# A change to a kernel

A Trainium2 kernel in raw Bass. Each change is traced through the code before it is run; then its result is given, and at the end why.

## The inputs

The reference program's inputs, by name, type and shape:

~~~text
L0_attn_x: float32 [4, 1024, 128]
L0_attn_W1: float32 [128, 256]
L0_attn_b1: float32 [256]
L0_attn_W2: float32 [128, 256]
L0_attn_b2: float32 [256]
L0_attn_conv_w: float32 [256, 4]
L0_attn_conv_b: float32 [256]
L0_attn_A_log: float32 [256, 16]
L0_attn_x_proj_w: float32 [256, 96]
L0_attn_dt_proj_w: float32 [64, 256]
L0_attn_dt_proj_b: float32 [256]
L0_attn_D_skip: float32 [256]
L0_attn_Wo: float32 [256, 128]
L0_attn_bo: float32 [128]
L0_ffn_router_w: float32 [8, 128]
L0_ffn_gate_w: float32 [8, 352, 128]
L0_ffn_up_w: float32 [8, 352, 128]
L0_ffn_down_w: float32 [8, 128, 352]
L0_c: float32 [4, 128]
L0_wmod: float32 [128, 768]
~~~

## The kernel

This version passes the check below. Parts that the changes do not touch are left out, as marked.

~~~python
from contextlib import ExitStack
import concourse.bass as bass
from concourse import mybir
fp32 = mybir.dt.float32
int32 = mybir.dt.int32
ALU = mybir.AluOpType
ACT = mybir.ActivationFunctionType
AX = mybir.AxisListType
ds = bass.ds
P = 128
BATCH, SEQ, HID = 4, 1024, 128
MLP, NSTATE, DTRANK, CONVK = 256, 16, 64, 4
EXPERTS, INTER, TOPK = 8, 352, 2
NTOK = BATCH * SEQ
HALVES = MLP // P
BANK = 512
CH = SEQ // P
SEG = SEQ // BANK
SEGS = NTOK // BANK
CS = BANK // P
STEPS = SEGS * NSTATE
LN_EPS = 1e-5
PROJ = DTRANK + 2 * NSTATE
GAPS = 2 * NSTATE
RING, S_SLOTS, DBU_BANKS, DA_SLOTS, C_GROUP, LAG = 6, 3, 3, 6, 4, 3
INNER = [(c * P, min(P, INTER - c * P)) for c in range(-(-INTER // P))]
NIN = len(INNER)
XS_SLOTS = 4
EARLY = BATCH - 1
REGION = NTOK
SPARE_TILES = EXPERTS - 1
FULL_TILES = EARLY * SEQ * TOPK // P - SPARE_TILES
OLD_TILES = EARLY * SEQ * TOPK // P + SPARE_TILES
TILES = NTOK * TOPK // P + SPARE_TILES
REST_TILES = TILES - FULL_TILES
SHARED_TILES, LAST_TILES = FULL_TILES, REST_TILES
KINDS = 2 * EXPERTS
MIX_STEPS = (64, 65, 67, 68, 70, 71)
ROW = HID + 8
# ... lines 40 to 50 left out
def adaln_kernel(nc, xT_d, w1_d, w2_d, wo_d, xproj_d, dtw_d, alog_d, conv_d, cols_d, bo_d, router_d,
# ... lines 52 to 54 left out
    results = nc.dram_tensor("results", (TOPK * NTOK + TILES * P, HID), fp32, kind="Internal").ap()
    ctx = ExitStack()
    with ctx:
# ... lines 58 to 68 left out
        w1c = sb("w1c", [P, CONVK, MLP])
# ... lines 70 to 73 left out
        A = sb("A", [P, HALVES, NSTATE])
# ... lines 75 to 77 left out
        corr_w = sb("corr_w", [32, MLP])
        late = sb("late", [32, CONVK])
        zhalf = sb("zhalf", [P, HALVES])
# ... lines 81 to 92 left out
        before = sb("before", [P, KINDS, KINDS])
        tile_i = sb("tile_i", [P, FULL_TILES], int32)
        tile_f = sb("tile_f", [P, FULL_TILES])
        place_i = sb("place_i", [P, TOPK * CH], int32)
        place_f = sb("place_f", [P, TOPK, CH])
# ... lines 98 to 104 left out
        HALO = CONVK - 1
        stage = [sb(f"stage{k}", [P, BANK]) for k in range(2)]
        xn = [sb(f"xn{k}", [P, BANK]) for k in range(2)]
        hT = [sb(f"hT{k}", [P, HALO + BANK]) for k in range(2)]
        FIRST, CHUNKS = SEG * CS, NTOK // P
        fbn = sb("fbn", [P, CHUNKS, 6])
        fstat = sb("fstat", [P, CHUNKS, 2])
        frs = sb("frs", [P, 5, CHUNKS])
# ... lines 113 to 120 left out
        BT = sb("BT", [P, 2, CS, NSTATE])
# ... lines 122 to 124 left out
        S = sb("S", [P, S_SLOTS, CS, MLP])
# ... lines 126 to 131 left out
        h2r = sb("h2r", [P, TOPK, CH, ROW])
        gateup_w = sb("gateup_w", [P, EXPERTS * 2 * INTER + NIN * P - INTER])
        SW = CS * EXPERTS
# ... lines 135 to 146 left out
        base = sb("base", [P, KINDS + 1])
        row_weight = sb("row_weight", [P, 2 * XS_SLOTS])
        pos = sb("pos", [P, TOPK, CH], int32)
# ... lines 150 to 155 left out
        w1 = ring_all[:, 2 * BANK:2 * BANK + MLP]
        convb = ring_all[:, 4 * BANK:4 * BANK + MLP * CONVK]
        down_w = soft[:, :, :, :].rearrange("p k a t -> p (k a t)").rearrange("p (c m) -> p c m", c=NIN)
        experts_w = gateup_w[:, 0:EXPERTS * 2 * INTER].rearrange("p (e k i) -> p e k i", e=EXPERTS, k=2)
        GATH_SLOTS = 24
        gath = ring_all[:, 0:GATH_SLOTS * TOPK * HID].rearrange("p (q j h) -> p q j h", j=TOPK, h=HID)
        def tiles_of(area, at, count, width=P):
            return area[:, at:at + count * width].rearrange("p (k h) -> p k h", k=count)
        front_all = uT[:, :, :].rearrange("p c m -> p (c m)")
        xs, xsT = tiles_of(front_all, 0, XS_SLOTS, ROW), tiles_of(front_all, (XS_SLOTS + 1) * P, 2)
        ob = tiles_of(xn[0], 0, XS_SLOTS)
# ... lines 167 to 169 left out
        psum = ctx.enter_context(nc.psum_tensor("psum", [P, 8 * BANK], fp32))
        def bank(i, n=1):
            return psum[:, i * BANK:(i + n) * BANK]
        PY = bank(0, 2)
        PYc = PY.rearrange("p (c m) -> p c m", c=CS)
        FB, FA, FT = bank(5), bank(6), bank(7)
        BANKS = {"FB": FB, "FA": FA, "FT": FT}
        def db(k, a):
# ... lines 178 to 183 stand in the diff
        def PG(k):
            return bank(2 + k % 2)
        def PU(k):
            return bank((4, 1)[k % 2])
        def PO(k):
            return bank((5, 0)[k % 2])[:, 0:P]
        PIECES = ["raw", "xn", "u0", "u1", "gate0", "gate1", "uT0", "uT1",
# ... lines 191 to 193 left out
        read = {n: sem(f"{n}_read") for n in PIECES}
# ... lines 195 to 197 left out
        setup = sem("setup")
        siluc_ready, mod_filled, mod_step, a_exp, corr_ready, corr_filled, const_ready = (
            sem(n) for n in ("siluc_ready", "mod_filled", "mod_step", "a_exp", "corr_ready", "corr_filled", "const_ready"))
        stat_filled, stat_read, fstat_ready, tstat_read, tstat_ready, halo_ready, gabo_added, dbias_filled = (
            sem(n) for n in ("stat_filled", "stat_read", "fstat_ready", "tstat_read", "tstat_ready", "halo_ready", "gabo_added",
                             "dbias_filled"))
        flog, fseed, fstep, frs_ready = ([sem(f"{n}{k}") for k in range(2)] for n in ("flog", "fseed", "fstep", "frs_ready"))
# ... lines 205 to 214 left out
        cleared = [sem(f"cleared{f}") for f in range(SEGS)]
# ... lines 216 to 223 left out
        results_loaded = [sem(f"results_loaded{k}") for k in range(GATH_SLOTS // CS)]
        mt_filled, mt_read, stored = (sem(n) for n in ("mt_filled", "mt_read", "stored"))
        ATTN_LOADS = 10
        FRONT = 10
# ... lines 228 to 232 left out
        CONSTS = 9
# ... lines 234 to 240 left out
        def places(gap, window):
            front = window + 2 if gap >= FRONT else window + 1
# ... lines 243 to 260 left out
        def _(sp):
# ... lines 262 to 285 left out
            def load_rows(group_):
                first = group_ * C_GROUP
                sp.wait_ge(c_stored, 16 * (first // NSTATE + 1))
                wait(sp, prod_ready, first - C_GROUP)
# ... lines 290 to 295 left out
            def clear(f, e):
                first, n = e * REGION + f * BANK, CS
                if e == EXPERTS:
                    first, n = EXPERTS * REGION, SPARE_TILES
                sp.dma_start(token_rows[first:first + n * P, :].rearrange("(k p) h -> p k h", p=P),
# ... lines 301 to 303 left out
            for s in range(SEGS):
                if s + 1 < SEGS:
# ... lines 306 to 310 left out
                if s == SEGS - 1:
                    clear(s, EXPERTS)
                    sp.wait_ge(delta_ready, SEGS * HALVES)
# ... lines 314 to 317 left out
                for group_ in range(s * per_seg + 2, (s + 1) * per_seg + 2):
                    if group_ < SEGS * per_seg:
# ... lines 320 to 322 left out
                if s + SEG + 2 < SEGS:
                    load_stage(s + SEG + 2)
            sp.wait_ge(read["dT1"], SEGS)
# ... lines 326 to 328 left out
            def load(t):
                row = sp.value_load(tile_row[0:1, ds(t, 1)], min_val=0, max_val=EXPERTS * REGION + (SPARE_TILES - 1) * P)
                wait(sp, xt_filled, t - XS_SLOTS + 1)
                wait(sp, places_read, 2 * (t - XS_SLOTS + 1))
                sp.dma_start(xs[:, t % XS_SLOTS, :], token_rows[ds(row, P), :]).then_inc(xs_loaded[t % XS_SLOTS], 16)
# ... lines 334 to 343 stand in the diff
            for t in range(TILES):
                if t == FULL_TILES:
                    sp.wait_ge(group[1], GROUP_STEPS[1])
                    for g in range(SEG):
                        sp.wait_ge(written[g], writes(BATCH))
# ... lines 349 to 355 left out
            for h in range(len(MIX_STEPS), SEGS):
                load_results(h)
        @block.gpsimd
        def _(pool):
            nc.gpsimd.memset(zeros[:, 0:HID], 0.0).then_inc(zeroed, 1)
            nc.gpsimd.memset(zeros[:, HID:], float(2 * (TOPK * NTOK + TILES * P))).then_inc(zeroed, 1)
            nc.gpsimd.memset(h2r[:, :, :, HID:], 0.0).then_inc(setup, 1)
            nc.gpsimd.memset(ident[:, :], 0.0).then_inc(setup, 1)
            nc.gpsimd.memset(below[:, :], 1.0).then_inc(setup, 1)
            nc.gpsimd.memset(before[:, :, :], 1.0).then_inc(setup, 1)
            nc.gpsimd.memset(ones[:, :], 1.0).then_inc(setup, 1)
# ... lines 367 to 373 stand in the diff
            nc.gpsimd.affine_select(out=ident[:, :], in_=ident[:, :], compare_op=ALU.not_equal, fill=1.0, base=0,
                                    pattern=[[-1, P]], channel_multiplier=1).then_inc(setup, 1)
            nc.gpsimd.affine_select(out=below[:, :], in_=below[:, :], compare_op=ALU.is_gt, fill=0.0, base=0,
                                    pattern=[[1, P]], channel_multiplier=-1).then_inc(setup, 1)
            nc.gpsimd.affine_select(out=before[:, :, :], in_=before[:, :, :], compare_op=ALU.is_gt, fill=0.0, base=0,
                                    pattern=[[1, KINDS], [-1, KINDS]], channel_multiplier=0).then_inc(setup, 1)
            nc.gpsimd.affine_select(out=late[:, :], in_=late[:, :], compare_op=ALU.is_gt, fill=0.0, base=HALO,
                                    pattern=[[-1, CONVK]], channel_multiplier=-1).then_inc(setup, 1)
            def scatter(f, c, j):
                g = f % SEG
                nc.gpsimd.indirect_dma_start(token_rows,
                                             bass.IndirectOffsetOnAxis(ap=pos[:, j, g * CS + c:g * CS + c + 1], axis=0),
                                             h2r[:, j, g * CS + c, :], None).then_inc(written[g], 16)
            def scatter_ready(f):
                b, g = divmod(f, SEG)
# ... lines 389 to 395 stand in the diff
                pool.wait_ge(places_ready, f + 1)
            def refine(v, rs, seeded, steps, base, done):
                seeded()
                nc.gpsimd.tensor_scalar(rs[1], v, LN_EPS, None, ALU.add).then_inc(steps, 1)
                pool.wait_ge(steps, base + 1)
                nc.gpsimd.tensor_tensor(rs[1], rs[1], rs[0], ALU.mult).then_inc(steps, 1)
                pool.wait_ge(steps, base + 2)
                nc.gpsimd.tensor_tensor(rs[1], rs[1], rs[0], ALU.mult).then_inc(steps, 1)
                pool.wait_ge(steps, base + 3)
                nc.gpsimd.tensor_scalar(rs[1], rs[1], -0.5, 1.5, ALU.mult, ALU.add).then_inc(steps, 1)
                pool.wait_ge(steps, base + 4)
                nc.gpsimd.tensor_tensor(rs[2], rs[1], rs[0], ALU.mult).then_inc(done, 1)
# ... lines 408 to 410 left out
            def add_bias(b):
                pool.wait_ge(stat_filled, SEG * (b + 1))
                nc.gpsimd.tensor_scalar(xT[:, b * SEQ:(b + 1) * SEQ], xT[:, b * SEQ:(b + 1) * SEQ], gabo[:, b:b + 1], None,
                                        ALU.add).then_inc(gabo_added, 1)
            def gap_work(gap, window):
                _, _, tail_ = places(gap, window)
                if window == -1 and gap == 5:
                    add_bias(0)
                if window == -1 and gap in (13, 14, 15):
                    add_bias(gap - 12)
                if window == -1 and gap == 19:
                    refine(fstat[:, FIRST:, 1], [frs[:, i, FIRST:] for i in (1, 2, 3)], lambda: pool.wait_ge(fseed[1], 1),
                           fstep[1], 0, fstep[1])
                    pool.wait_ge(fstep[1], 5)
                    nc.gpsimd.tensor_tensor(frs[:, 4, FIRST:], fstat[:, FIRST:, 0], frs[:, 3, FIRST:], ALU.mult).then_inc(fstep[1], 1)
                    pool.wait_ge(fstep[1], 6)
                    nc.gpsimd.tensor_scalar(frs[:, 4, FIRST:], frs[:, 4, FIRST:], -1.0, None, ALU.mult).then_inc(frs_ready[1], 1)
                if tail_ is not None and gap == 19:
                    tail_refine(tail_)
                f = routed(window)
# ... lines 431 to 434 left out
            def scale_in(k):
                s, n = divmod(k, NSTATE)
                own = pool_chunks(k)
                if own:
                    if n == 0:
                        pool.wait_ge(read["bt"], s + 1)
                        pool.wait_ge(read["dT1"], s + 1)
# ... lines 442 to 451 left out
            for k in range(STEPS):
# ... lines 453 to 456 left out
                if s % SEG == 0:
                    nc.gpsimd.tensor_copy(state[:, n, :], ring[:, k % RING, :, BANK - 1]).then_inc(kept, 1)
# ... lines 459 to 461 left out
                nc.gpsimd.tensor_tensor(ring[:, k % RING], ring[:, k % RING],
                                        Cb[:, group_ % 2, own, :].unsqueeze(1).to_broadcast([P, HALVES, BANK]),
# ... lines 464 to 466 left out
            for t in range(TILES):
                for f, first, step in ((EARLY_SEGS, 1, 2), (EARLY_SEGS + 1, 19, 2)):
                    i, rest = divmod(t - first, step)
                    if rest == 0 and 0 <= i < TOPK * CS:
                        if i == 0:
                            scatter_ready(f)
                        scatter(f, i // TOPK, i % TOPK)
                if t == 5:
                    tail_refine(SEGS - 1)
                pool.wait_ge(places_read, 2 * (t + 1))
                pool.wait_ge(o_read, t + 1)
                nc.gpsimd.indirect_dma_start(results,
# ... lines 479 to 482 left out
        def _(pe):
            def product(out, lhsT, rhs, start=True, stop=True):
                return nc.tensor.matmul(out, lhsT, rhs, start=start, stop=stop)
            def turn(out, block_in, start=True, first=0):
                at = slice(first, first + block_in.shape[0])
                return nc.tensor.matmul(out, block_in, ident[at, at],
                                        is_transpose=True, start=start, stop=True, skip_group_check=True)
            last_read = {"FA": None, "FB": None, "FT": None}
            def fill(name, where, count, work):
                if last_read[where]:
                    pe.wait_ge(*last_read[where])
                work(BANKS[where]).then_inc(filled[name], 1)
                last_read[where] = (read[name], count)
            def turns(name, where, count, area):
                def work(out):
                    for c in range(CS):
                        last = turn(out[:, c * P:(c + 1) * P], area[:, c * P:(c + 1) * P])
# ... lines 500 to 521 stand in the diff
                    tap(f, 1, gap - 23)
                if gap in (2, 5):
                    a = (gap - 2) // 3
                    fill(f"gate{a}", "FA", f + 1,
                         lambda out: product(out, w2[:, a * P:(a + 1) * P], hT[0][:, HALO:HALO + BANK]))
                if gap == 31:
                    pe.wait_ge(read["u1"], f + 1)
                    if last_read["FB"]:
                        pe.wait_ge(*last_read["FB"])
                    product(FB[0:PROJ, :], xproj[:, 0, :], u[:, f % 2, 0, :], True, False)
                if gap == 0:
                    product(FB[0:PROJ, :], xproj[:, 1, :], u[:, f % 2, 1, :], False, True).then_inc(filled["xproj"], 1)
                    last_read["FB"] = (read["xproj"], f + 1)
                if gap in (30, 1):
                    a = int(gap == 1)
                    turns(f"uT{a}", "FA", f + 1, u[:, f % 2, a, :])
            def project(gap, f):
                if gap in (3, 6):
                    a = (gap - 3) // 3
                    fill(f"dt{a}", "FB", f + 1,
                         lambda out: product(out, dtw[:, a * P:(a + 1) * P], xp[0:DTRANK, :]))
                if gap == 9:
                    def work(out):
                        for c in range(CS):
                            last = turn(out[:, c * NSTATE:(c + 1) * NSTATE], xp[DTRANK:DTRANK + NSTATE, c * P:(c + 1) * P],
                                        first=DTRANK)
                        return last
                    fill("bt", "FB", f + 1, work)
                    last_read["FB"] = (delta_ready, HALVES * (f + 1))
                if gap in (24, 26):
                    a = (gap - 24) // 2
                    turns(f"dT{a}", "FB", f + 1, delta[:, f % 2, a, :])
            def tail(gap, f):
                if gap in (8, 10):
# ... lines 556 to 558 left out
                    def work(out):
                        for c in range(CS):
                            last = turn(out[:, c * P:(c + 1) * P], ysb[:, c, a * P:(a + 1) * P])
                        return last
                    fill(f"yT{a}", "FT", f + 1, work)
                if gap == 12:
                    pe.wait_ge(read["yT1"], f + 1)
                    product(FT, wo[:, 0, :], yg[:, 0, :], True, False)
                if gap == 13:
                    product(FT, wo[:, 1, :], yg[:, 1, :], False, True).then_inc(filled["wo"], 1)
                    last_read["FT"] = (read["wo"], f + 1)
                if gap == 15:
                    turns("x1T", "FT", CS * (f + 1), xT[:, cut(f)])
                if gap == 24:
                    turns("hn", "FT", f + 1, xn[1])
                if gap == 27:
                    turns("rows", "FT", f + 1, hT[1][:, HALO:HALO + BANK])
                if gap == 29:
                    def work(out):
                        for c in range(CS):
                            last = product(out[:, c * EXPERTS:(c + 1) * EXPERTS], hT[1][:, HALO + c * P:HALO + (c + 1) * P],
                                           router[:, :])
                        return last
                    fill("logit", "FT", f + 1, work)
            def prefix(f, where):
                width = SW + EXPERTS
                pe.wait_ge(chosen_ready, f + 1)
                def work(out):
                    product(out[:, 0:width], below[:, :], both[:, SW:SW + width], True, False)
                    for j in range(1, CS + 1):
                        at = SW - j * EXPERTS
                        last = product(out[:, 0:width], ones[:, :], both[:, at:at + width], False, j == CS)
                    return last
                fill("prefix", where, f + 1, work)
# ... lines 593 to 598 stand in the diff
                    prefix(call, "FA" if window < SEGS else "FT")
                if inner_ is not None:
                    project(gap, inner_)
                if front_ is not None:
                    front(gap, front_)
            def turn_in(k, a):
# ... lines 605 to 609 left out
                for c in range(CS):
                    if s < SEGS - 1:
                        last = turn(db(k, a)[:, c * P:(c + 1) * P], S[:, k % S_SLOTS, c, a * P:(a + 1) * P])
                    else:
                        last = product(db(k, a)[:, c * P:(c + 1) * P], duT[:, s % 2, c, a * P:(a + 1) * P],
                                       S[:, k % S_SLOTS, c, 0:P])
                last.then_inc(turned_in, 1)
            def add_state(k, a):
                pe.wait_ge(prod_ready, k + 1)
                for c in range(CS):
                    last = turn(PYc[:, c, a * P:(a + 1) * P], ring[:, k % RING, a, c * P:(c + 1) * P], start=False)
                last.then_inc(summed, 1)
# ... lines 622 to 632 left out
            for k in range(6):
                last = product(bank(4)[:, k * BATCH:(k + 1) * BATCH], wmod[:, k, :], siluc[:, :])
            last.then_inc(mod_filled, 1)
            pe.wait_ge(setup, SETUP)
            def raw_turns(f):
                pe.wait_ge(loaded_x[f // SEG], 16)
                if f == SEG + 2:
                    pe.wait_ge(mod_step, MOD_STEPS)
                wait(pe, stat_read, CS * (f - 2) if f >= SEG + 3 else 0)
                for c in range(CS):
                    last = turn(stat_bank(f)[:, c * P:(c + 1) * P], xT[:, f * BANK + c * P:f * BANK + (c + 1) * P])
                last.then_inc(stat_filled, 1)
            for f in range(SEG):
                raw_turns(f)
            pe.wait_ge(corr_ready, HALVES)
            for a in range(HALVES):
                last = turn(FB[0:32, a * P:(a + 1) * P], corr_in[:, a, :])
            last.then_inc(corr_filled, 1)
            pe.wait_ge(mod_step, MOD_STEPS)
            for a in range(HALVES):
                product(FT[:, a * P:(a + 1) * P], ones[:, :], Ddiag[:, a, :])
# ... lines 654 to 667 stand in the diff
                s, n = divmod(k, NSTATE)
                for a in range(HALVES):
                    if k + 1 < STEPS:
                        turn_in(k + 1, a)
                    if n < LAG:
                        if s > 0:
# ... lines 674 to 683 left out
            for gap in range(TAIL_GAP):
                gap_work(gap, SEGS)
            def beside(i):
                gap = TAIL_GAP + i
                gap_work(gap % GAPS, SEGS + gap // GAPS)
            pe.wait_ge(loaded["gateup"], 32)
            pe.wait_ge(group[0], GROUP_STEPS[0])
            def gate_up(k, par):
# ... lines 692 to 694 left out
                for c in range(NIN):
                    last = product(PG(par)[:, c * P:(c + 1) * P], both_w[:, par % 2, c * P:(c + 1) * P], xsT[:, par % 2, :])
                last.then_inc(g_filled, 1)
                wait(pe, inner_ready, k - 1)
                if k == 1:
                    pe.wait_ge(y_out, SEGS)
                for c in range(NIN):
                    last = product(PU(par)[:, c * P:(c + 1) * P], both_w[:, par % 2, INTER + c * P:INTER + (c + 1) * P], xsT[:, par % 2, :])
                last.then_inc(u_filled, 1)
            def down(k, par, e):
                if k == 0:
                    pe.wait_ge(loaded["down"], 16 * NIN)
                pe.wait_ge(inner_ready, k + 1)
                wait(pe, o_read, k - 1)
                for c, (i0, w) in enumerate(INNER):
                    last = product(PO(par), innerT[0:w, par % 2, c * P:(c + 1) * P],
                                   down_w[0:w, c, ds(e * HID, HID)], c == 0, c == NIN - 1)
# ... lines 712 to 718 stand in the diff
                    wait(pe, mt_read, h)
                for c in range(CS):
                    for j in range(TOPK):
                        last = turn(PMX(h)[:, c * P:(c + 1) * P], gath[:, at * CS + c, j, :], start=j == 0)
                last.then_inc(mt_filled, 1)
            def tile(k, par, rnd):
                if k == FULL_TILES:
                    pe.wait_ge(group[1], GROUP_STEPS[1])
                if k + 1 < TILES:
# ... lines 728 to 731 left out
                    turn(PX, xs[:, slot, 0:HID]).then_inc(xt_filled, 1)
# ... lines 733 to 737 left out
            turn(PX, xs[:, 0, 0:HID]).then_inc(xt_filled, 1)
            tile_schedule(pe, tile, beside, combine, 0)
        @block.scalar
        def _(act):
            def modulate(name, where, f, k):
                b = f // SEG
                act.wait_ge(filled[name], f + 1)
                nc.scalar.activation(hT[k][:, HALO:HALO + BANK], BANKS[where], ACT.Identity, scale=mod[:, 3 * k + 1, b:b + 1],
                                     bias=mod[:, 3 * k, b:b + 1]).then_inc(read[name], 1)
            def front(gap, f):
                if gap == 16:
                    wait(act, filled["gate1"], f)
# ... lines 750 to 756 stand in the diff
                    act.wait_ge(frs_ready[int(f >= SEG)], 1)
                    wait(act, filled["xn"], f)
                    source = FA if f >= SEG else stat_bank(f)
                    for c in range(CS):
                        at = slice(f * CS + c, f * CS + c + 1)
                        nc.scalar.activation(xn[0][:, c * P:(c + 1) * P], source[:, c * P:(c + 1) * P], ACT.Identity,
                                             scale=frs[:, 3, at], bias=frs[:, 4, at]).then_inc(read["raw"], 1)
# ... lines 764 to 770 stand in the diff
                    act.wait_ge(filled[f"gate{a}"], f + 1)
                    wait(act, read[f"yT{a}"], f - 2)
                    nc.scalar.activation(gate[:, f % 3, a, :], FA, ACT.Tanh, scale=0.5, bias=b2half[:, a:a + 1]
                                         ).then_inc(read[f"gate{a}"], 1)
                if gap == 2:
                    act.wait_ge(filled["xproj"], f + 1)
                    wait(act, c_stored, 16 * f)
                    nc.scalar.activation(xp[:, :], FB[0:PROJ, :], ACT.Identity, bias=xbias[:, 0:1]).then_inc(read["xproj"], 1)
            def project(gap, f):
                if gap == 12:
                    act.wait_ge(filled["bt"], f + 1)
                    wait(act, scaled_pool, pool_scaled((f - 1) * NSTATE - 1))
                    nc.scalar.copy(BT[:, f % 2].rearrange("p c n -> p (c n)"), FB[:, 0:CS * NSTATE]).then_inc(read["bt"], 1)
                if gap in (5, 8):
# ... lines 785 to 787 left out
                    nc.scalar.activation(ev[:, a, :], FB, ACT.Abs, bias=cols[:, 3, a:a + 1]).then_inc(av_ready, 1)
                    nc.scalar.activation(rv[:, a, :], FB, ACT.Relu, bias=cols[:, 3, a:a + 1]).then_inc(read[f"dt{a}"], 1)
                if gap in (9, 10):
                    a = gap - 9
                    act.wait_ge(av_ready, f * HALVES + a + 1)
                    nc.scalar.activation(ev[:, a, :], ev[:, a, :], ACT.Exp, scale=-1.0).then_inc(e_ready, 1)
                if gap == 18:
                    act.wait_ge(e_ready, (f + 1) * HALVES)
                    nc.scalar.activation(lw[:, :, :], ev[:, :, :], ACT.Ln, bias=1.0).then_inc(lw_ready, 1)
                if gap in (12, 21):
                    a = int(gap == 21)
                    act.wait_ge(read["bt"], f + 1)
                    wait(act, delta_ready, f * HALVES + a)
                    nc.scalar.activation(FB, ev[:, a, :], ACT.Identity, bias=1.0).then_inc(w_ready, 1)
            def tail(gap, f):
                if gap == 18:
                    act.wait_ge(tstat_ready, CS * (f + 1))
                    nc.scalar.activation(trs[:, 0, :], tstat[:, :, 1], ACT.Ln, bias=eps[:, 0:1]).then_inc(tlog, 1)
                if gap == 19:
                    act.wait_ge(tlog, f + 1)
                    nc.scalar.activation(trs[:, 1, :], trs[:, 0, :], ACT.Exp, scale=-0.5).then_inc(tseed, 1)
                if gap == 26:
                    modulate("hn", "FT", f, 1)
                if gap == 28:
# ... lines 812 to 814 left out
                    nc.scalar.copy(h2r[:, :, g * CS:(g + 1) * CS, 0:HID],
                                   FT.rearrange("p (c h) -> p c h", c=CS).unsqueeze(1).to_broadcast([P, TOPK, CS, HID])
                                   ).then_inc(read["rows"], 1)
            def front_seeds(k, step):
                part = slice(0, FIRST) if k == 0 else slice(FIRST, CHUNKS)
                if step == 0:
                    act.wait_ge(fstat_ready, (FIRST, CHUNKS)[k])
                    nc.scalar.activation(frs[:, 0, part], fstat[:, part, 1], ACT.Ln, bias=eps[:, 0:1]).then_inc(flog[k], 1)
                else:
                    act.wait_ge(flog[k], 1)
                    nc.scalar.activation(frs[:, 1, part], frs[:, 0, part], ACT.Exp, scale=-0.5).then_inc(fseed[k], 1)
            def routing(gap, f):
                if gap == 0:
                    act.wait_ge(route, f * ROUTE_STEPS + 2)
                    nc.scalar.activation(FT[:, 2 * SW:3 * SW], FT[:, SW:2 * SW], ACT.Exp).then_inc(prob_exp, 1)
            def gap_work(gap, window):
                front_, inner_, tail_ = places(gap, window)
                if 0 <= window - 2 < SEGS:
                    routing(gap, window - 2)
                if inner_ is not None:
                    project(gap, inner_)
                if tail_ is not None:
# ... lines 837 to 842 stand in the diff
                s, n = divmod(k, NSTATE)
                if n == 0:
                    act.wait_ge(read["bt"], s + 1)
                    act.wait_ge(read["dT1"], s + 1)
                wait(act, turned_in, HALVES * (k - S_SLOTS + 1))
                for c in range(CS - pool_chunks(k)):
                    if s < SEGS - 1:
                        nc.scalar.activation(S[:, k % S_SLOTS, c, :], duT[:, s % 2, c, :], ACT.Identity,
                                             scale=BT[:, s % 2, c, n:n + 1]).then_inc(scaled_act, 1)
                    else:
                        nc.scalar.activation(S[:, k % S_SLOTS, c, 0:P], ident[:, :], ACT.Identity,
                                             scale=BT[:, s % 2, c, n:n + 1]).then_inc(scaled_act, 1)
            def decay(k, a):
# ... lines 856 to 859 left out
                nc.scalar.activation(dA[:, (k * HALVES + a) % DA_SLOTS, :], delta[:, s % 2, a, :], ACT.Exp,
                                     scale=A[:, a, n:n + 1]).then_inc(da_ready, 1)
            act.wait_ge(loaded["c"], 48)
            nc.scalar.activation(siluc[:, :], cT[:, :], ACT.Silu).then_inc(siluc_ready, 1)
            act.wait_ge(mod_step, 2)
            for step in range(2):
                front_seeds(0, step)
# ... lines 867 to 877 stand in the diff
                    decay(k, a)
            for k in range(STEPS):
                s, n = divmod(k, NSTATE)
                if k + 2 < STEPS:
                    scale_in(k + 2)
# ... lines 883 to 886 left out
            for gap in range(TAIL_GAP):
                gap_work(gap, SEGS)
            def beside(i):
                gap = TAIL_GAP + i
                gap_work(gap % GAPS, SEGS + gap // GAPS)
# ... lines 892 to 908 left out
            def combine(h):
                act.wait_ge(mt_read, h + 1)
                cut_ = slice(h * BANK, (h + 1) * BANK)
                act.dma_start(outT_d[:, cut_], xT[:, cut_]).then_inc(stored, 16)
# ... lines 913 to 915 left out
        def _(dve):
            V = nc.vector
            def normalise(f):
                for c in range(CS):
                    V.tensor_scalar(xn[1][:, c * P:(c + 1) * P], FT[:, c * P:(c + 1) * P], tstat[:, c, 0:1], trs[:, 3, c:c + 1],
                                    ALU.subtract, ALU.mult).then_inc(read["x1T"], 1)
            def front(gap, f):
                if gap in (31, 2):
                    a = int(gap == 2)
                    dve.wait_ge(filled[f"uT{a}"], f + 1)
                    V.tensor_scalar(uT[:, :, a * P:(a + 1) * P], FA.rearrange("p (c d) -> p c d", c=CS), 1.0, None, ALU.add
                                    ).then_inc(read[f"uT{a}"], 1)
# ... lines 928 to 991 left out
            def routing(gap, f):
                b, g = divmod(f, SEG)
                cut_ = slice(g * CS, (g + 1) * CS)
# ... lines 995 to 1147 left out
            def gap_work(gap, window):
                front_, inner_, tail_ = places(gap, window)
# ... lines 1150 to 1174 left out
            V.memset(mean_w[:, :], 1.0 / HID).then_inc(mod_step, 1)
            V.memset(eps[:, :], LN_EPS).then_inc(mod_step, 1)
            V.memset(both[:, :], 0.0).then_inc(mod_step, 1)
            V.memset(corr_in[:, :, :], 0.0).then_inc(mod_step, 1)
            dve.wait_ge(setup, SETUP)
            V.tensor_copy(tile_f[:, :], tile_i[:, :]).then_inc(mod_step, 1)
            V.tensor_scalar(tile_128[:, :], tile_i[:, :], float(P), None, ALU.mult).then_inc(mod_step, 1)
            V.tensor_scalar(tile_127[:, :], tile_i[:, 0:NTOK // P], float(P), float(P - 1), ALU.mult, ALU.add).then_inc(mod_step, 1)
            V.memset(region_1[:, :], float(REGION)).then_inc(mod_step, 1)
            for k in range(0, KINDS, EXPERTS):
                V.tensor_scalar(region_f[:, k:k + EXPERTS], tile_i[:, 0:EXPERTS], float(REGION), None, ALU.mult).then_inc(mod_step, 1)
            V.tensor_scalar(starts[:, :], tile_i[:, 0:EXPERTS], float(REGION), None, ALU.mult).then_inc(mod_step, 1)
            V.tensor_copy(place_f[:, :, :], place_i[:, :].rearrange("p (j c) -> p j c", j=TOPK)).then_inc(mod_step, 1)
# ... lines 1188 to 1195 left out
            V.tensor_scalar(mod[:, 1:5:3, :], mod[:, 1:5:3, :], 1.0, None, ALU.add).then_inc(mod_step, 1)
# ... lines 1197 to 1199 left out
            V.scalar_tensor_tensor(gates, gates, -1.0, modt[:, :, :], ALU.add, ALU.mult).then_inc(mod_step, 1)
# ... lines 1201 to 1203 left out
            def raw_stats(f):
                dve.wait_ge(stat_filled, f + 1)
                for c in range(CS):
                    V.bn_stats(fbn[:, f * CS + c, :], stat_bank(f)[:, c * P:(c + 1) * P]).then_inc(stat_read, 1)
                for c in range(CS):
                    dve.wait_ge(stat_read, f * CS + c + 1)
                    V.bn_aggr(fstat[:, f * CS + c, :], fbn[:, f * CS + c, :]).then_inc(fstat_ready, 1)
            for f in range(SEG):
                raw_stats(f)
            dve.wait_ge(loaded["attn"], 16 * ATTN_LOADS)
            for a in range(HALVES):
                V.tensor_scalar(Ddiag[:, a, :], ident[:, :], cols[:, 4, a:a + 1], None, ALU.mult).then_inc(mod_step, 1)
            V.tensor_scalar(b2half[:, :], cols[:, 1, :], 0.5, None, ALU.mult).then_inc(mod_step, 1)
            V.tensor_scalar(xproj[:, :, :], xproj[:, :, :], 0.5, None, ALU.mult).then_inc(mod_step, 1)
            V.tensor_scalar(falling[:, :], tile_i[:, 0:EXPERTS], -1.0, float(EXPERTS), ALU.mult, ALU.add).then_inc(mod_step, 1)
            dve.wait_ge(mod_step, MOD_STEPS)
            for a in range(HALVES):
# ... lines 1221 to 1226 stand in the diff
            V.tensor_tensor(zhalf[:, :], zhalf[:, :], cols[:, 0, :], ALU.mult).then_inc(const_ready, 1)
            dve.wait_ge(const_ready, 3)
            V.tensor_tensor(zhalf[:, :], zhalf[:, :], cols[:, 2, :], ALU.add).then_inc(const_ready, 1)
            dve.wait_ge(const_ready, 4)
            V.tensor_scalar(zhalf[:, :], zhalf[:, :], 0.5, None, ALU.mult).then_inc(const_ready, 1)
            dve.wait_ge(corr_filled, 1)
            V.tensor_copy(corr_w[:, :], FB[0:32, 0:MLP]).then_inc(const_ready, 1)
            dve.wait_ge(a_exp, 1)
            V.tensor_scalar(A[:, :, :], A[:, :, :], -1.0, None, ALU.mult).then_inc(const_ready, 1)
# ... lines 1236 to 1259 stand in the diff
                scan(k, 0)
                gap_work(2 * n, s)
                scan(k, 1)
                gap_work(2 * n + 1, s)
            for gap in range(TAIL_GAP):
                gap_work(gap, SEGS)
            def beside(i):
                gap = TAIL_GAP + i
                gap_work(gap % GAPS, SEGS + gap // GAPS)
            def turned(k, par):
# ... lines 1270 to 1273 left out
                at = k % (2 * XS_SLOTS)
                dve.wait_ge(xs_loaded[slot], 16 * (rnd + 1))
                wait(dve, given[slot], 16 * (rnd - 1))
                V.tensor_copy(row_weight[:, at:at + 1], xs[:, slot, HID + 1:HID + 2]).then_inc(places_read, 1)
                V.tensor_tensor(result_at[:, at:at + 1], xs[:, slot, HID:HID + 1], aside[:, k:k + 1], ALU.min
                                ).then_inc(places_read, 1)
            def tile(k, par, rnd):
                if k + 1 < TILES:
                    turned(k + 1, par + 1)
                if 0 <= k - 2 < TILES:
# ... lines 1284 to 1286 left out
                    at = (k - 2) % (2 * XS_SLOTS)
                    dve.wait_ge(places_read, 2 * (k - 1))
                    V.tensor_scalar(ob[:, slot, :], PO(par), row_weight[:, at:at + 1], None, ALU.mult).then_inc(o_read, 1)
# ... lines 1290 to 1295 left out
            def combine(h):
                cut_ = slice(h * BANK, (h + 1) * BANK)
# ... lines 1298 to 1302 left out
def kernel(**inputs):
# ... lines 1304 to 1308 left out
    at, ff = "L0_attn_", "L0_ffn_"
# ... lines 1310 to 1325 left out
    token_tables, result_tables = (
        [nc.dram_tensor(f"{name}{k}", (n, HID), mb.dt.float32, kind="Internal").ap() for k, n in enumerate(sizes)]
# ... lines 1328 to 1332 left out
~~~

## The check

Each version is built for the chip and then run in the instruction-level simulator with its race detector on. The run must end, and the outputs must be finite and agree with the reference within bounds. A version can fail by a data race, a semaphore race, a deadlock, NaN or inf, wrong values, a read of memory that it has not written, or a refusal by the build. The simulator fills memory that was never written with NaN and refuses most reads of bytes that still belong to an earlier tile.

## Change 1, to the kernel above

~~~diff
--- before.py
+++ after.py
@@ -178,6 +178,10 @@
             return bank(2 + (k * HALVES + a) % DBU_BANKS)
         def stat_bank(f):
             return bank(f if f < SEG else 2 + (f - SEG) % 3)
+        def xn_bank(f):
+            return "FT" if f == 1 else "FA"
+        def u_bank(f, a):
+            return "FT" if f == 1 and a == 1 else "FA"
         PX, PM = bank(6)[:, 0:P], bank(7)
         def PMX(h):
             return bank(6) if h == BATCH * SEG - 1 else PM
@@ -334,10 +338,10 @@
             def load_results(h):
                 at = h % (GATH_SLOTS // CS)
                 wait(sp, mt_filled, h - GATH_SLOTS // CS + 1)
-                for j in range(TOPK):
-                    first = j * NTOK + h * BANK
-                    sp.dma_start(gath[:, at * CS:(at + 1) * CS, j, :],
-                                 results[first:first + BANK, :].rearrange("(c p) h -> p c h", p=P)).then_inc(results_loaded[at], 16)
+                first = h * TOPK * BANK
+                sp.dma_start(gath[:, at * CS:(at + 1) * CS, :, :].rearrange("p c j h -> p (c j h)"),
+                             results[first:first + TOPK * BANK, :].rearrange("(p r) h -> p (r h)", p=P)
+                             ).then_inc(results_loaded[at], 16)
             def results_given(tiles):
                 for k in range(XS_SLOTS):
                     sp.wait_ge(given[k], 16 * len(range(k, tiles, XS_SLOTS)))
@@ -367,7 +371,8 @@
             nc.gpsimd.memset(late[:, :], 1.0).then_inc(setup, 1)
             nc.gpsimd.memset(gateup_w[:, EXPERTS * 2 * INTER:], 0.0).then_inc(setup, 1)
             nc.gpsimd.iota(tile_i[:, :], pattern=[[1, FULL_TILES]], base=0, channel_multiplier=0).then_inc(setup, 1)
-            nc.gpsimd.iota(place_i[:, :], pattern=[[NTOK, TOPK], [P, CH]], base=0, channel_multiplier=1).then_inc(setup, 1)
+            nc.gpsimd.iota(place_i[:, :], pattern=[[1, TOPK], [TOPK * BANK, SEG], [TOPK, CS]], base=0,
+                                channel_multiplier=TOPK * CS).then_inc(setup, 1)
             nc.gpsimd.iota(aside_i[:, :], pattern=[[P, TILES]], base=TOPK * NTOK, channel_multiplier=1).then_inc(setup, 1)
             nc.gpsimd.iota(lane_i[:, :], pattern=[[1, 1]], base=0, channel_multiplier=1).then_inc(setup, 1)
             pool.wait_ge(setup, 11)
@@ -389,7 +394,7 @@
                 cut_ = slice(g * CS, (g + 1) * CS)
                 wait(pool, written[g], writes(b))
                 pool.wait_ge(read["rows"], f + 1)
-                nc.gpsimd.tensor_scalar(h2r[:, :, cut_, HID], place_f[:, :, cut_], float(b * SEQ), None, ALU.add
+                nc.gpsimd.tensor_scalar(h2r[:, :, cut_, HID], place_f[:, :, cut_], float(b * TOPK * SEQ), None, ALU.add
                                         ).then_inc(places_ready, 1)
                 pool.wait_ge(cleared[f], 16 * (EXPERTS + (f == SEGS - 1)))
                 pool.wait_ge(read["prefix"], f + 1)
@@ -500,22 +505,25 @@
                     return last
                 fill(name, where, count, work)
             def tap(f, a, k):
+                where = u_bank(f, a)
                 if k == 0:
-                    pe.wait_ge(*last_read["FA"])
-                last = product(FA, w1c[:, k, a * P:(a + 1) * P], hT[0][:, k:k + BANK], k == 0, k == CONVK - 1)
+                    pe.wait_ge(read["xn"], f + 1)
+                    if last_read[where]:
+                        pe.wait_ge(*last_read[where])
+                last = product(BANKS[where], w1c[:, k, a * P:(a + 1) * P], hT[0][:, k:k + BANK], k == 0, k == CONVK - 1)
                 if k == CONVK - 1:
                     if f % SEG == 0:
-                        last = nc.tensor.matmul(FA[:, 0:CONVK], corr_w[:, a * P:(a + 1) * P], late[:, :],
+                        last = nc.tensor.matmul(BANKS[where][:, 0:CONVK], corr_w[:, a * P:(a + 1) * P], late[:, :],
                                                 start=False, stop=True, skip_group_check=True)
                     last.then_inc(filled[f"u{a}"], 1)
-                    last_read["FA"] = (read[f"u{a}"], f + 1)
+                    last_read[where] = (read[f"u{a}"], f + 1)
             def front(gap, f):
                 if gap == 10 and f >= SEG:
                     pe.wait_ge(staged[f % 2], 16 * (f // 2))
                     turns("raw", "FA", CS * (f + 1), stage[f % 2])
                 if gap == 14:
                     pe.wait_ge(read["raw"], CS * (f + 1))
-                    turns("xn", "FA", f + 1, xn[0])
+                    turns("xn", xn_bank(f), f + 1, xn[0])
                 if 17 <= gap < 21:
                     tap(f, 0, gap - 17)
                 if 23 <= gap < 27:
@@ -593,6 +601,8 @@
             def gap_work(gap, window):
                 front_, inner_, tail_ = places(gap, window)
                 call = routed(window)
+                if window == -1 and 14 <= gap < 27:
+                    front_ = None
                 if tail_ is not None:
                     tail(gap, tail_)
                 if call is not None and gap == 7:
@@ -654,14 +664,22 @@
             for a in range(HALVES):
                 last = product(FT[0:PROJ, MLP:MLP + 1], xproj[:, a, :], ones[:, 0:1], a == 0, a == HALVES - 1)
             last.then_inc(dbias_filled, 1)
-            pe.wait_ge(const_ready, CONSTS)
             pe.wait_ge(loaded["attn"], 16 * ATTN_LOADS)
             for window in (-2, -1):
                 for gap in range(GAPS):
+                    if (window, gap) == (-2, 17):
+                        pe.wait_ge(const_ready, CONSTS)
                     gap_work(gap, window)
-                    if window == -1 and gap in (6, 10):
-                        for f in range(SEG, SEG + 3) if gap == 6 else range(SEG + 3, SEGS):
+                    if (window, gap) == (-2, 21):
+                        for f in range(SEG, SEG + 3):
                             raw_turns(f)
+                    if (window, gap) == (-2, 26):
+                        front(14, 1)
+                    if (window, gap) == (-1, 9):
+                        for f in range(SEG + 3, SEGS):
+                            raw_turns(f)
+                        for beside_ in (17, 18, 19, 20, 23, 24, 25, 26):
+                            front(beside_, 1)
             for a in range(HALVES):
                 turn_in(0, a)
             for k in range(STEPS):
@@ -712,7 +730,7 @@
                 last.then_inc(o_filled, 1)
             def combine(h):
                 at = h % (GATH_SLOTS // CS)
-                pe.wait_ge(results_loaded[at], 16 * TOPK * (h // (GATH_SLOTS // CS) + 1))
+                pe.wait_ge(results_loaded[at], 16 * (h // (GATH_SLOTS // CS) + 1))
                 if h == BATCH * SEG - 1:
                     pe.wait_ge(xt_read, TILES)
                 else:
@@ -750,7 +768,7 @@
                     old = zeros[:, 0:HALO] if f % SEG == 0 else hT[0][:, BANK:HALO + BANK]
                     nc.scalar.copy(hT[0][:, 0:HALO], old).then_inc(halo_ready, 1)
                     act.wait_ge(halo_ready, f + 1)
-                    modulate("xn", "FA", f, 0)
+                    modulate("xn", xn_bank(f), f, 0)
                 if gap == 13:
                     if f >= SEG:
                         act.wait_ge(filled["raw"], f - SEG + 1)
@@ -764,7 +782,7 @@
                 if gap in (22, 28):
                     a = int(gap == 28)
                     act.wait_ge(filled[f"u{a}"], f + 1)
-                    nc.scalar.activation(u[:, f % 2, a, :], FA, ACT.Tanh, scale=0.5, bias=zhalf[:, a:a + 1]
+                    nc.scalar.activation(u[:, f % 2, a, :], BANKS[u_bank(f, a)], ACT.Tanh, scale=0.5, bias=zhalf[:, a:a + 1]
                                          ).then_inc(read[f"u{a}"], 1)
                 if gap in (4, 7):
                     a = int(gap == 7)
@@ -837,6 +855,8 @@
                     tail(gap, tail_)
                 if window == -1 and gap in (18, 19):
                     front_seeds(1, gap - 18)
+                if window == -1 and gap in (13, 16):
+                    front_ = None
                 if front_ is not None:
                     front(gap, front_)
             def scale_in(k):
@@ -867,11 +887,16 @@
             act.wait_ge(loaded["attn"], 16 * ATTN_LOADS)
             nc.scalar.activation(A[:, :, :], A[:, :, :], ACT.Exp).then_inc(a_exp, 1)
             act.wait_ge(mod_step, MOD_STEPS)
-            act.wait_ge(const_ready, CONSTS)
             act.wait_ge(zeroed, 2)
             for window in (-2, -1):
                 for gap in range(GAPS):
+                    if (window, gap) == (-2, 22):
+                        act.wait_ge(const_ready, CONSTS)
                     gap_work(gap, window)
+                    if (window, gap) == (-2, 22):
+                        front(13, 1)
+                    if (window, gap) == (-1, 8):
+                        front(16, 1)
             for k in (0, 1):
                 scale_in(k)
                 for a in range(HALVES):
@@ -1221,6 +1246,18 @@
                 V.tensor_scalar(corr_in[:, a, 0:CONVK], conv[:, a, :], cols[:, 0, a:a + 1], -1.0, ALU.mult, ALU.mult
                                 ).then_inc(corr_ready, 1)
             V.reduce_sum(zhalf[:, :], conv[:, :, :], AX.X).then_inc(const_ready, 1)
+            rs = [frs[:, i, 0:FIRST] for i in (1, 2, 3)]
+            dve.wait_ge(fseed[0], 1)
+            V.scalar_tensor_tensor(rs[1], fstat[:, 0:FIRST, 1], LN_EPS, rs[0], ALU.add, ALU.mult).then_inc(fstep[0], 1)
+            dve.wait_ge(fstep[0], 1)
+            V.tensor_tensor(rs[1], rs[1], rs[0], ALU.mult).then_inc(fstep[0], 1)
+            dve.wait_ge(fstep[0], 2)
+            V.tensor_scalar(rs[1], rs[1], -0.5, 1.5, ALU.mult, ALU.add).then_inc(fstep[0], 1)
+            dve.wait_ge(fstep[0], 3)
+            V.tensor_tensor(rs[2], rs[1], rs[0], ALU.mult).then_inc(fstep[0], 1)
+            dve.wait_ge(fstep[0], 4)
+            V.scalar_tensor_tensor(frs[:, 4, 0:FIRST], fstat[:, 0:FIRST, 0], -1.0, rs[2], ALU.mult, ALU.mult
+                                   ).then_inc(frs_ready[0], 1)
             V.tensor_tensor(w1c[:, :, :], w1.unsqueeze(1).to_broadcast([P, CONVK, MLP]),
                             convb.rearrange("p (d k) -> p k d", k=CONVK), ALU.mult).then_inc(const_ready, 1)
             dve.wait_ge(const_ready, 2)
@@ -1236,24 +1273,15 @@
             dve.wait_ge(dbias_filled, 1)
             V.tensor_copy(Drow[:, :], FT[:, 0:MLP]).then_inc(const_ready, 1)
             V.tensor_copy(xbias[:, :], FT[0:PROJ, MLP:MLP + 1]).then_inc(const_ready, 1)
-            rs = [frs[:, i, 0:FIRST] for i in (1, 2, 3)]
-            dve.wait_ge(fseed[0], 1)
-            V.scalar_tensor_tensor(rs[1], fstat[:, 0:FIRST, 1], LN_EPS, rs[0], ALU.add, ALU.mult).then_inc(fstep[0], 1)
-            dve.wait_ge(fstep[0], 1)
-            V.tensor_tensor(rs[1], rs[1], rs[0], ALU.mult).then_inc(fstep[0], 1)
-            dve.wait_ge(fstep[0], 2)
-            V.tensor_scalar(rs[1], rs[1], -0.5, 1.5, ALU.mult, ALU.add).then_inc(fstep[0], 1)
-            dve.wait_ge(fstep[0], 3)
-            V.tensor_tensor(rs[2], rs[1], rs[0], ALU.mult).then_inc(fstep[0], 1)
-            dve.wait_ge(fstep[0], 4)
-            V.scalar_tensor_tensor(frs[:, 4, 0:FIRST], fstat[:, 0:FIRST, 0], -1.0, rs[2], ALU.mult, ALU.mult
-                                   ).then_inc(frs_ready[0], 1)
             dve.wait_ge(const_ready, CONSTS)
             for window in (-2, -1):
                 for gap in range(GAPS):
                     gap_work(gap, window)
-                    if window == -1 and gap in (10, 14):
-                        for f in range(SEG, SEG + 3) if gap == 10 else range(SEG + 3, SEGS):
+                    if (window, gap) == (-2, 22):
+                        for f in range(SEG, SEG + 3):
+                            raw_stats(f)
+                    if (window, gap) == (-1, 10):
+                        for f in range(SEG + 3, SEGS):
                             raw_stats(f)
             for k in range(STEPS):
                 s, n = divmod(k, NSTATE)
~~~

### Trace

1. The hunks in order.
 - `xn_bank`, `u_bank`: segment 1's `xn` goes to FT (bank 7), and so does half 1 of its `u`. All else stays in FA (bank 6).
 - `load_results`: one DMA replaces two. Rows start at `h*1024`, destination `gath` slot `at`, +16 on `results_loaded[at]`.
 - `place_i`: new iota pattern and multiplier. `places_ready` op: offset `b*TOPK*SEQ`.
 - PE `tap` and `front(14)`: bank by name, plus a wait on `read["xn"]`.
 - PE `gap_work`: segment 1's front is dropped at window -1, gaps 14..26. The loop moves `const_ready`, `raw_turns`, `front(14,1)` and the taps.
 - PE `combine`: count 16 per round.
 - ACT: bank names; gaps 13 and 16 of window -1 dropped and called earlier; `const_ready` moved to (-2,22).
 - DVE: the first `frs` block moves before `w1c`; `raw_stats` moves.

2. Result rows. The iota gives `j + 1024*g + 2*c + 8*p`; its 2*2*4 = 16 values fill `[P, TOPK*CH]`, and `place_f` views them as (j, g*4+c). Adding `b*2048` gives `h*1024 + 8p + 2c + j` with h = 2b+g. The load's `"(p r) h -> p (r h)"` reads row `h*1024 + 8p + r`, and `"p c j h -> p (c j h)"` places r = 2c + j. For h=5, p=3, c=2, j=1 both sides give 5149. The largest place is 8191, below the aside base 8192 and exact in fp32. The slot is 4*2*128 contiguous fp32, 1024 on each side. The mapping matches.

3. Does the new layout let a late write meet an early load? Segments 0..5 occupy rows 0..6143, while batch 3 writes rows 6144..8191. The regions are disjoint, as the sets of tokens were before. The wait for given tiles is not altered.

4. `results_loaded`: h=0..5 use slots 0..5 and reach 16. h=6 waits `mt_filled` >= 1, reuses slot 0 and reaches 32; PE waits 16*(6//6+1) = 32. One DMA in flight per semaphore, full count awaited, which is what the Trainium skill's DMA page asks for.

5. DVE's moved block. `fseed[0]` comes from ACT's `front_seeds(0, 1)`, which stands before its `attn` wait and needs `fstat_ready` 8 and `mod_step` 2, both earlier on DVE. No cycle. Each dependent operation waits on `fstep[0]` 1..4, which meets the Vector page's warning that the DRAIN after every DVE op does not cover a same-engine read-after-write. `const_ready` still runs reduce 1, w1c 2, zhalf 3, 4, 5, corr_w 6, A 7, Drow 8, xbias 9 = CONSTS.

6. Does the later `const_ready` wait expose anything? ACT window -2 before gap 22 does gap 13 (`frs`, guarded by `frs_ready[0]`) and gap 16 (`zeros`, `mod`, guarded by `zeroed` and `mod_step`). `zhalf` is first read at gap 22, after the wait. PE before gap 17 does only `front(14,0)` into FA using `ident`, under `setup`. `w1c` and `corr_w` are read from gap 17 on. FB is refilled at gap 31 and FT after gap 26, both behind value 9. The setup matmuls printed use banks 0, 1, 4, 5 and 7; no printed setup line uses FA.

7. PE window -2 by hand. Gap 14: `read["raw"]` 4, `filled["xn"]`=1. Gap 17: `const_ready` 9, `read["xn"]` 1 from ACT gap 16. Gap 20: `filled["u0"]`=1. After 21: `raw_turns(2,3,4)` to banks 2, 3, 4; segment 4 waits `mod_step` because bank 4 held the modulation. Their `stat_read` wait is 0 and these banks have no other printed user yet. Gap 23 waits `read["u0"]` 1 (ACT gap 22). After 26: `front(14,1)` needs `read["raw"]` 8.

8. ACT `front(13,1)` after (-2,22): waits `filled["xn"]` 1, so the transpose of the old `xn[0]` is complete before the overwrite. It reads bank 1, filled by `raw_turns(1)`; DVE's bn_stats of bank 1 precedes `frs_ready[0]`, so no two-engine collision. PE then writes FT with `last_read["FT"]` None. The earlier DVE readers, `Drow` and `xbias`, are constants 8 and 9, already waited.

9. ACT `front(16,1)` after (-1,8). Could it overwrite `hT[0]` under segment 0's readers? It waits `filled["gate1"]` 1, the last matmul on `hT[0]` for f=0 (PE gap 5), and matmuls complete in program order. The halo copy follows, then `halo_ready` 2, then `modulate` from FT with `filled["xn"]` 2. PE gap 5 needs `read["gate0"]` from ACT gap 4 and `read["uT1"]` from DVE gap 2, all earlier. No cycle.

10. PE after (-1,9): `raw_turns(5,6,7)` reuse banks 2, 3, 4 under `stat_read` 12, 16, 20. DVE supplies 20 after (-2,22), from `stat_filled` 3..5 made at PE's (-2,21). Then the taps: half 0 into FA waits `read["xn"]` 2 and `read["gate1"]` 1 (ACT gap 7). Half 1 into FT waits `read["xn"]` 2, which also frees FT. `filled["u0"]`, `filled["u1"]` become 2; `last_read["FT"]` = (`read["u1"]`, 2).

11. Does the bank split lose an ordering? At (-1,30) `uT0` fills FA after `read["u0"]` 2, which is also the write of `u[:, 1, 0]`. `uT1` reads `u[:, 1, 1]` in window 0 gap 1; PE waited `read["u1"]` 2 at (-1,31). ACT reads FA at gap 22 and FT at gap 28 through `u_bank`, agreeing with PE. The correction matmul runs only for f%2 == 0, so not in FT. The next FT user goes through `last_read`, so it waits for ACT's gap 28.

12. Dropped gaps: PE's 14..26 omit exactly 14, 17..20 and 23..26, all called by hand (gap 10 does nothing for f=1). ACT's 13 and 16 are called once each. `read["raw"]` and `read["xn"]` keep their order for segment 2: window 0 gap 13 waits `filled["xn"]` 2, gap 16 waits `filled["gate1"]` 2.

13. The rest: DVE `raw_stats(5..7)` after (-1,10) gives `fstat_ready` 32 before ACT gap 18 needs it. Pool's `add_bias(b)` waits `stat_filled` 2(b+1), so the transpose that reads that batch has completed even though it now comes earlier; `gabo` was already needed by `add_bias(0)` under a weaker count. The issue order of the `loaded_x` DMAs is left out; PE now waits for batches 1 and 2 at (-2,21).

14. No printed line leads to a failure. The riskiest new access is the early overwrite of `hT[0]` for segment 1, closed by `wait(act, filled["gate1"], f)`; next is FT's first reuse, closed by PE's `const_ready` wait at (-2,17). The remaining risk sits in omitted setup loads. The forecast is a pass.

Verdict before the run: it passes the check (chance of passing: 87 in 100).

### Result

The version passed the check. It also gave the right result on a Trainium2 chip.

## Why change 1 passed

A near version failed with a data race:

~~~text
RaceCondition: Single-core race (core 0)
READ(hT0) without proper synchronization with prior op WRITE(hT0) which is Activation instruction #24, but this READ is only synchronized with Activation instructions through #23.
Prior Instruction I-9947 : ACT TensorCopy wait:S[gate1_filled]>=1 out=[dt.float32@hT0_set:[[515, 128], [1, 3]]] in=[dt.float32@hT0_set+512:[[515, 128], [1, 3]]]  update:S[halo_ready]++1
[cut]
~~~

From that version to this one:

~~~diff
--- before.py
+++ after.py
@@ -508,5 +508,7 @@
                 where = u_bank(f, a)
                 if k == 0:
-                    pe.wait_ge(*last_read[where])
+                    pe.wait_ge(read["xn"], f + 1)
+                    if last_read[where]:
+                        pe.wait_ge(*last_read[where])
                 last = product(BANKS[where], w1c[:, k, a * P:(a + 1) * P], hT[0][:, k:k + BANK], k == 0, k == CONVK - 1)
                 if k == CONVK - 1:
~~~

The easiest place to break is the first tap of segment 1, half 0. `xn_bank(1)` moves the segment's `xn` to FT, while `u_bank(1, 0)` leaves the tap in FA. The tap at (-1, 9) therefore finds `last_read["FA"]` = (`read["gate1"]`, 1), left by the gate fill, and that says nothing about `hT[0]`.

In the kernel before the change, `xn` also went through FA, so `pe.wait_ge(*last_read["FA"])` was a wait on `read["xn"]`. It freed the bank and at the same time ordered the read of `hT[0]` after its write.

The new `pe.wait_ge(read["xn"], f + 1)` restores that. ACT increments `read["xn"]` on `modulate`, which follows `act.wait_ge(halo_ready, f + 1)`, so count 2 covers both the halo copy and the body.

The near version had only `pe.wait_ge(*last_read[where])`. Its message names the write: a TensorCopy into 3 columns of `hT0`, waiting for `gate1_filled` >= 1 and updating `halo_ready`. That is the halo copy of `front(16, 1)`. The reader was synchronized only through #23, likely the Relu of `project` at gap 8 that updates `read["dt1"]`, which PE awaits before it fills `bt` at (-1, 9); it comes after ACT's read of gate1 and just before the halo copy. The reader is not printed and is likely `tap(1, 0, 0)`.

The rule, that a read needs synchronization which covers the other engine's write, comes from the message. The architecture page agrees: engines synchronize only through semaphores.

The trace in hindsight. Step 10 decided it: "half 0 into FA waits `read["xn"]` 2 and `read["gate1"]` 1". It recorded the wait that matters but did not say that the first of the two orders the `hT[0]` read, nor that the bank split had removed that order. Step 11 asked about a lost ordering and tested only banks and `u`. Step 14 ranked the opposite direction first, the overwrite of `hT[0]`, closed by `filled["gate1"]`.

Recounted: place 5149, CONSTS 9, `stat_read` 12, 16, 20, `fstat_ready` 32.

Step 13 left the issue order of the `loaded_x` DMAs open, since those lines are left out. The passing run shows that it causes no deadlock.

To carry over. When a change moves one producer's result to another PSUM bank while its consumer stays in the old one, check whether the old bank-free wait also ordered the consumer's SBUF read, here `hT[0]`, and whether an explicit wait now replaces it.
